# A change to a kernel

A Trainium2 kernel in raw Bass. Each change is traced through the code before it is run; then its result is given, and at the end why.

## The inputs

From the reference program:

~~~python
kernel_name = 'mk_perceiver_d1_seqx_r4_138c11'
~~~

The reference program's inputs, by name, type and shape:

~~~text
x: float32 [32, 64, 256]
ctx_1024: float32 [32, 1601, 256]
L0_xattn_Wq: float32 [256, 256]
L0_xattn_bq: float32 [256]
L0_xattn_Wk: float32 [256, 256]
L0_xattn_bk: float32 [256]
L0_xattn_Wv: float32 [256, 256]
L0_xattn_bv: float32 [256]
L0_xattn_Wp: float32 [256, 256]
L0_xattn_bp: float32 [256]
L0_attn_attn_circuit_params: float32 [16, 16]
L0_attn_ffn_circuit_params: float32 [16]
L0_attn_w1: float32 [1024, 16]
L0_attn_b1: float32 [1024]
L0_attn_w2: float32 [256, 1024]
L0_attn_b2: float32 [256]
L0_attn_gamma1: float32 [256]
L0_attn_beta1: float32 [256]
L0_attn_gamma2: float32 [256]
L0_attn_beta2: float32 [256]
L0_ffn_sg: float32 [704, 256]
L0_ffn_su: float32 [704, 256]
L0_ffn_sd: float32 [256, 704]
L0_ffn_rg: float32 [7, 704, 256]
L0_ffn_ru: float32 [7, 704, 256]
L0_ffn_rd: float32 [7, 256, 704]
L0_ffn_wr: float32 [7, 256]
L0_ffn_rb: float32 [7]
~~~

## The kernel

This version passes the check below. Parts that the changes do not touch are left out, as marked.

~~~python
import numpy as np
from contextlib import ExitStack
import concourse.bass as bass
from concourse import mybir
F32 = mybir.dt.float32
F32R = mybir.dt.float32r
ALU = mybir.AluOpType
ACT = mybir.ActivationFunctionType
AX = mybir.AxisListType
P = 128
B, SQ, D = 32, 64, 256
SK = 1601
H, HD = 16, 16
NC = D // P
PAIRS = H // 2
KG = 401
QK = 4
KT = 13
W = KT * 32
SKP = QK * W
TILES_A_STEP = 2
NT = B * SQ // P
NH = NC * B
KSTEPS = NC * QK
VSTEPS = -(-KT // TILES_A_STEP)
STEPS = KSTEPS + VSTEPS
K = lambda m, q: ("k", m, q)
V = lambda t: ("v", t)
STEP_ORDER = [K(0, 0), K(0, 1), K(0, 2), K(0, 3), V(0), V(2), K(1, 0), V(4), K(1, 1), K(1, 2), K(1, 3), V(6), V(8), V(10), V(12)]
FIRST_ORDER = [K(0, 0), K(0, 1), K(0, 2), K(0, 3), K(1, 0), K(1, 1), V(0), K(1, 2), K(1, 3), V(2), V(4), V(6), V(8), V(10), V(12)]
# ... lines 31 to 37 stand in the diff
FF = 1024
FC = FF // P
E, EI = 7, 704
EC = -(-EI // P)
NEXP = E + 1
TOK = B * SQ
GT = 4
NG = NT // GT
# ... lines 46 to 48 left out
NBLK = (TOPK * TOK + E * (BR - 1)) // BR
HEAD = TOK // BR // 2
NALL = NBLK + 2 * HEAD
SLOTS = NBLK * BJ
PLACES = (1 + TOPK * NT) * P
ASIDE = 528
COMBINED_IN = {NALL - 3: range(0, 4), NALL - 2: range(4, 9), NALL - 1: range(9, NT)}
# ... lines 56 to 64 stand in the diff
        plan = [[(0, 4), (0, 5), (0, 6)], [(0, 7), (0, 8), (0, 9)], [(0, 10), (0, 11), (0, 12)], [(0, 13), (0, 14), (1, 0), (1, 1)]]
    elif h % 2 == 0:
        plan = [[], [(n + 1, 2), (n + 1, 3), (n + 1, 4)], [(n + 1, 5), (n + 1, 6)], [(n + 1, 7), (n + 1, 8), (n + 1, 9)]]
    else:
        plan = [[], [(n + 1, 10), (n + 1, 11)], [(n + 1, 12), (n + 1, 13)], [(n + 1, 14), (n + 2, 0), (n + 2, 1)]]
    return [[z for z in quarter if z[0] < B] for quarter in plan]
class Chain:
    def __init__(self, eng, sem):
        self.eng, self.sem, self.n = eng, sem, 0
    def __call__(self, ins):
        self.n += 1
        ins.then_inc(self.sem, 1)
# ... lines 77 to 83 stand in the diff
        ps = lambda n, s: ctx.enter_context(nc.psum_tensor(n, s, F32))
        sem = lambda n: ctx.enter_context(nc.semaphore(n))
        with ExitStack() as circuit:
            sbc = lambda n, s, d=F32: circuit.enter_context(nc.sbuf_tensor(n, s, d))
# ... lines 88 to 105 left out
        raw = sb("a_raw", [P, SKP])
        wq_sb = raw[:, 0:NC * D].rearrange("p (k d) -> p k d", k=NC)
        c_hi, c_lo = sb("a_chi", [P, 2, NC, SKP], F32R), sb("a_clo", [P, 2, NC, SKP], F32R)
# ... lines 109 to 115 stand in the diff
        v_of = lambda n: v_odd if n % 2 else v_even
        early = probs[:].rearrange("p s j k -> p (s j k)")
        w_raw = early[:, 0:2 * NC * D].rearrange("p (w k d) -> p w k d", w=2, k=NC)
        first_ctx = early[:, 2 * NC * D:2 * NC * (D + SKP)].rearrange("p (s k c) -> p s k c", s=2, k=NC)
# ... lines 120 to 125 stand in the diff
        bq_sb = sb("q_bq", [P, NC])
        bk_sb, bv_sb = sb("a_bk", [P, NC]), sb("a_bv", [P, NC])
        wp_sb = sb("a_wp", [P, NC, D])
        bp_sb = sb("a_bp", [P, D])
        a_id_sb = sb("a_id", [P, P])
        mark = sb("a_marks", [P, 100])
        tick = sb("a_tick", [P, 1])
        nmax, lowest, bias = sb("a_nmax", [P, 2, HALF * HALF]), sb("a_low", [HALF * HALF, 2, 32]), sb("a_bias", [P, 2, HALF * HALF])
        esum, extra, sums = sb("a_esum", [P, 2, HALF, 4]), sb("a_ex", [P, HALF]), sb("a_sums", [P, 2, HALF, 4])
        sums_in = sb("a_sin", [32, HALF, 4, 32])
        inverse, o_part = sb("a_inv", [32, HALF * 4]), sb("a_op", [P, 2, 4 * SQ])
# ... lines 137 to 139 left out
        ps_s, ps_k0, ps_m, ps_o, ps_k1 = ps("a_pss", [P, HALF, 512]), ps("a_psk", [P, 512]), ps("a_psm", [P, 512]), ps("a_pso", [P, 512]), ps("a_psl", [P, 512])
        step_bank = lambda at: ps_k1 if at % 2 else ps_k0
        x_all_loaded = [sem(f"q_xl{g}") for g in range(3)]
        wq_loaded = sem("q_w_loaded")
        stat_done, aggr_done, rows_var_done, pow_done, norm_done = (
# ... lines 145 to 150 stand in the diff
        kv_filled, kv_copied = sem("a_kvf"), sem("a_kvc")
        s_filled, max_ready, max_turned, max_reduced, max_spread, bias_ready = (
            sem("a_sf"), sem("a_mr"), sem("a_mt"), sem("a_mre"), sem("a_ms"), sem("a_br"))
        exp_done, extra_ready, sums_ready, sums_spread, turned = sem("a_ed"), sem("a_er"), sem("a_sur"), sem("a_sus"), sem("a_tu")
        o_filled, total_filled, inverse_ready, sums_filled, o_copied, o_scaled, o_ready = (
            sem("a_of"), sem("a_tf"), sem("a_iv"), sem("a_suf"), sem("a_oc"), sem("a_os"), sem("a_or"))
        bv_laid, bv_filled, bp_ready = sem("a_bvl"), sem("a_bvf"), sem("a_bpr")
        y_filled, x1_biased, x1_ready, x1_summed, x1_free = sem("a_yf"), sem("a_xb"), sem("a_x1r"), sem("a_x1s"), sem("a_x1f")
        loaded, by_set, expo_set, zero_stored, stored, dv = sem("f_ld"), sem("f_by"), sem("f_es"), sem("f_zs"), sem("f_st"), sem("f_dv")
# ... lines 160 to 163 left out
        x1_loaded = [sem(f"f_xl{g}") for g in range(len(GROUPS))]
        var_done, rstd_done, scale_set, centred = ([sem(f"f_{n}{i}") for i in range(4)] for n in ("vd", "rd", "ss", "ce"))
        rounded, reduced, zeroed, cosines = sem("f_ro"), sem("f_re"), sem("f_hz"), sem("f_co")
        w1_split, q_centred, q_angle, q_cosines, q_ready = sem("f_w1s"), sem("f_qce"), sem("f_qa"), sem("f_qc"), sem("f_qr")
        qt_filled, qt_copied, h_filled, h_copied, f_filled, f_added = sem("f_qf"), sem("f_qtc"), sem("f_hf"), sem("f_hc"), sem("f_ff"), sem("f_fa")
        x2_ready = sem("f_x2")
        xt_filled, xt_copied, l_filled, l_copied = sem("f_xf"), sem("f_xc"), sem("f_lf"), sem("f_lc")
# ... lines 171 to 173 left out
        DVE_ORDER = order(
            "inverse.0 rows.0 scan.0 residual.0 turns.3 scan.1 scale1.0 q_angles.0 residual.1 turns.4 circuit.0 turns.5 scan.2 turns.6 residual.2 last_rows.0 scale1.1 scale1.2 affine.0 "
# ... lines 176 to 193 left out
        POOL_ORDER = order(
            "pow1.0 w1.0 pow1.1 pow1.2 by.0 pow1.3 pow1.4 pow2.0 pow1.5 pow3.0 pow2.1 pow2.2 pow3.1 pow3.2 pow2.3 pow3.3 pow2.4 pow3.4 pow2.5 pow3.5 ")
# ... lines 196 to 207 left out
        tokens = lambda g: slice(g * 512, (g + 1) * 512)
        row_bank = lambda i: (ps_k0[:], ps_m[:], ps_o[:], ps_k1[:])[i % 4]
        @block.sync
        def _(sp):
            def load_ctx(n, k):
                sp.dma_start(raw[:], ctxT[n, :, k, :]).then_inc(ctx_loaded, 16)
# ... lines 214 to 216 left out
            for dst, src in ((a_id_sb[:], ident), (wq_sb, wq), (bq_sb[:], bq), (mark[:], marks)):
# ... lines 218 to 220 left out
            sp.dma_start(w_raw[:, 0], wk).then_inc(w_loaded, 16)
            sp.dma_start(w_raw[:, 1], wv).then_inc(w_loaded, 16)
            sp.dma_start(first_ctx[:, 0], ctxT[0]).then_inc(first_loaded, 16)
            for dst, src in ((bk_sb[:], bk), (bv_sb[:], bv), (wp_sb[:], wp), (bp_sb[:], rows[:, 0])):
                sp.dma_start(dst, src).then_inc(const_loaded, 16)
# ... lines 226 to 237 stand in the diff
                if h % 4 == 1 and t >= 0:
                    sp.wait_ge(x1_summed, 2 * t + 2)
                    sp.dma_start(x1_scr[t], x_t[:]).then_inc(x1_free, 16)
            for h in range(NH - 2):
                period(h)
            sp.wait_ge(kv_filled, STEPS * B)
            for dst, src in ((row[:], rows), (id_sb[:], ident), (b1_sb[:], b1), (w2_sb[:], w2), (wr_sb[:], wr), (rb_sb[:], rb)):
                sp.dma_start(dst, src).then_inc(loaded, 16)
# ... lines 246 to 252 stand in the diff
            sp.wait_ge(o_filled, 2 * B)
            for dst, src in ahead:
                sp.dma_start(dst, src).then_inc(stored, 16)
            sp.wait_ge(zeroed, HEADS_ZERO)
            sp.dma_start(rows_scr[0:P, :], heads[:, NT - 1, :]).then_inc(zero_stored, 16)
            for g in range(len(GROUPS)):
                sp.wait_ge(centred[3], g + 1)
                t0, n = GROUPS[g]
                for k in range(TOPK):
                    r0 = (1 + k * NT + t0) * P
                    sp.dma_start(rows_scr[r0:r0 + n * P, :].rearrange("(t p) d -> p t d", p=P), a[:, tiles(g), :]).then_inc(stored, 16)
            sp.wait_ge(stored, 16 * (len(ahead) + TOPK * len(GROUPS)))
        @block.gpsimd
        def _(pool):
            def ctx_high(n, k, src):
                nc.gpsimd.tensor_tensor(out=tick[:], in0=tick[:], in1=tick[:], op=ALU.mult).then_inc(ticked, 1)
                nc.gpsimd.tensor_copy(c_hi[:, n % 2, k], src).then_inc(ctx_hi_done, 1)
            def ctx_low(n, k, src):
                pool.wait_ge(ctx_hi_done, NC * (n - 1) + k + 1)
                for q in range(QK):
                    cols = slice(q * W, (q + 1) * W)
# ... lines 274 to 284 stand in the diff
                pool.wait_ge(exp_done, HALF * (at + 1))
                if h > 1 and i == 0:
# ... lines 287 to 293 stand in the diff
                pool.wait_ge(inverse_ready, h + 1)
                if h > 0:
                    pool.wait_ge(sums_filled, h)
                nc.gpsimd.tensor_tensor(out=sums_in[:].rearrange("p j q b -> p (j q) b"),
                                        in0=inverse[:].unsqueeze(2).to_broadcast([32, 4 * HALF, 32]),
                                        in1=mark[0:32, DIAG].unsqueeze(1).to_broadcast([32, 4 * HALF, 32]), op=ALU.mult).then_inc(sums_spread, 1)
            def gather(h):
# ... lines 301 to 303 left out
                nc.gpsimd.tensor_tensor(out=o_part[:, h % 2, 0:P], in0=o_part[:, h % 2, 0:P], in1=o_part[:, h % 2, P:2 * P], op=ALU.mult).then_inc(o_scaled, 1)
# ... lines 305 to 307 left out
                nc.gpsimd.tensor_tensor(out=oT[:, m, SQ * b:SQ * (b + 1)], in0=o_part[:, h % 2, 0:SQ], in1=o_part[:, h % 2, SQ:2 * SQ], op=ALU.add).then_inc(o_ready, 1)
# ... lines 309 to 316 left out
            for g in range(NG):
# ... lines 318 to 328 left out
            def period(h):
# ... lines 330 to 335 left out
                if n + 2 < B:
# ... lines 337 to 341 left out
                if n + 2 < B:
# ... lines 343 to 346 left out
                if k == 1 and n + 2 < B:
# ... lines 348 to 351 left out
            nc.gpsimd.memset(x1_ex[:], -0.5).then_inc(expo_set, 1)
            def angles_by(n, span):
                pool.wait_ge(x1_summed, 2 * span.stop)
                nc.gpsimd.tensor_scalar(x1_by[:, 1, span], x1_mv[:, span, 0], -1.0 / (2.0 * np.pi), None, ALU.mult).then_inc(by_set, 1)
                nc.gpsimd.tensor_scalar(x1_rs[:, span], x1_mv[:, span, 1], EPS, None, ALU.add).then_inc(by_set, 1)
                pool.wait_ge(expo_set, 1)
                pool.wait_ge(by_set, 6 * n + 2)
                nc.gpsimd.tensor_tensor(out=x1_rs[:, span], in0=x1_rs[:, span], in1=x1_ex[:, span], op=ALU.pow).then_inc(by_set, 1)
                pool.wait_ge(by_set, 6 * n + 3)
                nc.gpsimd.tensor_scalar(x1_by[:, 0, span], x1_rs[:, span], 1.0 / (2.0 * np.pi), None, ALU.mult).then_inc(by_set, 1)
                nc.gpsimd.tensor_tensor(out=x1_by[:, 1, span], in0=x1_by[:, 1, span], in1=x1_rs[:, span], op=ALU.mult).then_inc(by_set, 1)
                pool.wait_ge(by_set, 6 * n + 5)
                nc.gpsimd.tensor_scalar(x1_by[:, 1, span], x1_by[:, 1, span], 0.25, None, ALU.add).then_inc(by_set, 1)
            pool.wait_ge(x1_free, 16 * (NT - 2) + 1)
            pool.wait_ge(ctx_split, NC * (B - 1))
            pool.wait_ge(kv_filled, STEPS * (B - 1))
            for i in range(len(GROUPS) - 1):
                pool.dma_start(x1[:, tiles(i), :], x1_scr[tiles(i)].rearrange("t p d -> p t d")).then_inc(x1_loaded[i], 16)
# ... lines 370 to 375 left out
            pool.wait_ge(kv_filled, STEPS * B)
# ... lines 377 to 389 left out
            for i in range(KNOWN_IN, NT - 2):
                last = nc.gpsimd.tensor_scalar(u[:, i, :], x1[:, i, :], x1_by[:, 0, i:i + 1], x1_by[:, 1, i:i + 1], ALU.mult, ALU.add)
            last.then_inc(centred[0], 1)
            less_extra(NH - 1, 1)
# ... lines 394 to 399 stand in the diff
            gather(NH - 2)
            add_bias(NT - 1)
            spread_sums(NH - 1)
            pool.wait_ge(turned, HALF * NH)
# ... lines 404 to 416 left out
            for stage, g in POOL_ORDER:
                if stage == "w1":
# ... lines 419 to 427 left out
        def _(act):
            def exponentials(h, i, some=range(HALF)):
                at = HALF * h + i
# ... lines 431 to 437 stand in the diff
            def copy_bias(h):
                act.wait_ge(max_spread, h + 1)
                nc.scalar.copy(bias[:, h % 2, :], ps_m[:, P:P + HALF * HALF]).then_inc(bias_ready, 1)
# ... lines 441 to 446 left out
            def copy_steps(steps):
                for n, s in steps:
                    at = STEPS * n + s
                    act.wait_ge(kv_filled, at + 1)
                    kind, *of = order_of(n)[s]
                    if kind == "k":
                        m, q = of
                        if n > 0:
                            act.wait_ge(s_filled, HALF * HALF * (NC * (n - 1) + m + 1))
                        nc.scalar.activation(keys[:, m, q * KG:(q + 1) * KG], step_bank(at)[:, 0:KG], ACT.Identity, bias=bk_sb[:, m:m + 1]).then_inc(kv_copied, 1)
                    else:
# ... lines 458 to 460 left out
                        if t < KT - 1:
                            nc.scalar.copy(v_of(n)[:, t:t + 2, :], step_bank(at)[:].rearrange("p (t d) -> p t d", t=2)).then_inc(kv_copied, 1)
                        else:
                            nc.scalar.activation(v_of(n)[:, t, :], step_bank(at)[:, 0:D], ACT.Identity, scale=mark[:, KEPT]).then_inc(kv_copied, 1)
            def copy_rows(g):
                for k in range(NC):
                    i = NC * g + k
                    act.wait_ge(q_rows_filled, i + 1)
                    nc.scalar.copy(rowsT[:, k, tokens(g)], row_bank(i)).then_inc(q_rows_copied, 1)
            def queries(g):
                act.wait_ge(wq_loaded, 64)
# ... lines 472 to 478 stand in the diff
                act.wait_ge(x1_loaded[group_of[i]], 32 if i == UNITS - 1 else 16)
                if 2 * i + 1 >= KNOWN_IN:
                    act.wait_ge(kv_filled, STEPS * B)
                for t in range(2 * i, 2 * i + 2):
                    last = nc.scalar.activation(u[:, t, :], x1[:, t, :], ACT.Identity, bias=x1_by[:, 1, t:t + 1], scale=x1_by[:, 0, t:t + 1])
# ... lines 484 to 534 left out
            act.wait_ge(kv_filled, STEPS * B)
            def centre(g, n, out, src):
# ... lines 537 to 540 left out
                for i in each(g):
                    last = nc.scalar.activation(out[:, i, cols], src[:, i, cols], ACT.Identity, bias=shift[:, i:i + 1], scale=rstd[:, i:i + 1])
                last.then_inc(centred[n], 1)
            for stage, g in ACT_ORDER:
# ... lines 545 to 547 left out
                elif stage == "table":
                    nc.scalar.activation(first_sin[:], x1_ex[:, 0:1], ACT.Sin)
                elif stage == "centre_q":
                    act.wait_ge(scale_set[1], g + 1)
                    for i in each(g):
                        last = nc.scalar.activation(a[:, i, 0:HD], t[:, i, 0:HD], ACT.Identity, bias=shift[:, i:i + 1], scale=rstd[:, i:i + 1])
                    last.then_inc(q_centred, 1)
                elif stage == "angle":
                    angles(units_to(g) - 1)
                elif stage == "cos":
# ... lines 558 to 563 left out
                elif stage == "centre1":
                    centre(g, 1, a, t)
                elif stage == "q_cos":
# ... lines 567 to 570 left out
                elif stage == "exp_table":
                    nc.scalar.activation(first_exp[:], x1_ex[:, 0:1], ACT.Exp)
                elif stage == "copy_q":
# ... lines 574 to 579 left out
                elif stage == "relu":
                    i, j, g = g, g % FC, g // FC
                    n = GROUPS[g][1]
                    if j == 0 and g == 0:
                        act.wait_ge(o_filled, 2 * B)
# ... lines 585 to 589 left out
                    nc.scalar.activation(hT[:, g % 2, j, 0:n * P], ps_h[:, i % 2, 0:n * P], ACT.Relu, bias=b1_sb[:, j:j + 1]).then_inc(h_copied, 1)
                elif stage == "centre2":
                    centre(g, 2, a, c)
                elif stage == "centre3":
                    centre(g, 3, a, x1)
                elif stage == "copy_x":
# ... lines 596 to 600 left out
        def _(dve):
            def take_scores(h, i):
                at = HALF * h + i
# ... lines 604 to 615 stand in the diff
                nc.vector.tensor_reduce(lowest[:, h % 2, :], ps_m[0:HALF * HALF, 0:P].rearrange("u (g b) -> u b g", g=QK), AX.X, ALU.min).then_inc(max_reduced, 1)
# ... lines 617 to 625 stand in the diff
                    dve.wait_ge(sums_spread, h)
                nc.vector.reciprocal(inverse[:], ps_s[0:32, 0, W:W + 4 * HALF]).then_inc(inverse_ready, 1)
            def residual(t):
                dve.wait_ge(x1_biased, t + 1)
# ... lines 630 to 634 left out
                nc.vector.bn_aggr(out=x1_mv[:, t, :], in_=x_stats[:]).then_inc(x1_summed, 1)
# ... lines 636 to 645 left out
            def normalise_rows(g):
                dve.wait_ge(pow_done, g + 1)
                for t in range(GT * g, GT * (g + 1)):
                    nc.vector.tensor_scalar(x_sb[:, t, :], x_sb[:, t, :], rows_mv[:, t, 0:1], rows_rstd[:, t:t + 1],
                                            ALU.subtract, ALU.mult).then_inc(norm_done, 1)
# ... lines 651 to 680 left out
            def period(h):
                for i in range(HALF):
                    taken = (h + 1, i + 1) if i < HALF - 1 else (h + 2, 0)
                    if i == 2 and h > 0:
                        if h + 1 < NH:
                            dve.wait_ge(s_filled, HALF * (HALF * (h + 1) + 3) + 1)
# ... lines 687 to 695 left out
                    if h == NH - 1:
                        for z in TURNS_IN[i]:
                            if z == 0:
                                dve.wait_ge(s_filled, HALF * HALF * NH)
# ... lines 700 to 706 left out
            def v(ins):
                ch(ins)
# ... lines 709 to 717 left out
            def shift_of(g, n):
                dve.wait_ge(rstd_done[n], g + 1)
                nc.vector.scalar_tensor_tensor(out=shift[:, tiles(g)], in0=mv[:, tiles(g), 0], scalar=-1.0, in1=rstd[:, tiles(g)],
                                               op0=ALU.mult, op1=ALU.mult).then_inc(scale_set[n], 1)
            def many(z, g, width=D):
                return z.unsqueeze(1).to_broadcast([P, GROUPS[g][1], width])
            for stage, g in DVE_ORDER:
# ... lines 725 to 727 left out
                elif stage == "last_rows":
                    residual(NT - 1)
                elif stage == "turns":
                    round_turns(g)
                    leave_turns(g)
                elif stage == "round":
                    round_turns(units_to(g) - 1)
                elif stage == "reduce":
                    leave_turns(units_to(g) - 1)
                elif stage == "rows":
                    dve.wait_ge(loaded, 16 * 7)
                    dve.wait_ge(sums_ready, HALF * NH)
                    ch(nc.vector.tensor_tensor(ffn_row[:], row[:, B1, :], row[:, FB, :], ALU.add))
                    ch(nc.vector.tensor_scalar(q_row[:, 0, :], row[:, G1, 0:HD], 1.0 / (2.0 * np.pi), None, ALU.mult))
                    ch(nc.vector.tensor_scalar(q_row[:, 1, :], row[:, B1, 0:HD], 1.0 / (2.0 * np.pi), 0.25, ALU.mult, ALU.add))
                    ch.wait()
                elif stage == "scan":
                    dve.wait_ge(cosines, g + 1)
                    v(nc.vector.tensor_tensor_scan(f(t), f(c), f(heads), 0.0, ALU.mult, ALU.add))
                elif stage == "residual":
                    v(nc.vector.scalar_tensor_tensor(out=f(t), in0=f(u), scalar=2.0 * np.pi, in1=f(t), op0=ALU.mult, op1=ALU.add))
                    sums(g, 1, t)
                elif stage in ("scale1", "scale2", "scale3"):
                    shift_of(g, int(stage[-1]))
                elif stage == "q_angles":
# ... lines 753 to 757 left out
                    v(nc.vector.tensor_tensor(z(qx), a[:, tiles(g), 0:HD], many(q_row[:, 0, :], g, HD), ALU.mult))
# ... lines 759 to 761 left out
                elif stage == "affine":
                    dve.wait_ge(centred[1], g + 1)
                    v(nc.vector.tensor_tensor(t[:, tiles(g), :], a[:, tiles(g), :], many(row[:, G1, :], g), ALU.mult))
                    affine_done[g] = ch(nc.vector.tensor_tensor(t[:, tiles(g), :], t[:, tiles(g), :], many(ffn_row[:], g), ALU.add))
                elif stage == "circuit":
                    n = GROUPS[g][1]
                    dve.wait_ge(q_cosines, g + 1)
                    v(nc.vector.tensor_tensor_scan(f(qs), f(qc), f(q_heads), 0.0, ALU.mult, ALU.add))
                    v(nc.vector.tensor_copy(qt[:, tiles(g), 0:3:2, :], qs[:, tiles(g), :].unsqueeze(2).to_broadcast([P, n, 2, HD])))
                    nc.vector.tensor_tensor(qt[:, tiles(g), 1, :], qs[:, tiles(g), :], qt[:, tiles(g), 0, :].bitcast(F32), ALU.subtract).then_inc(q_ready, 1)
                elif stage == "add":
# ... lines 773 to 776 left out
                elif stage == "sums":
                    dve.wait_ge(f_added, units_to(g))
                    sums(g, 2, c)
                elif stage == "second":
                    dve.wait_ge(centred[2], g + 1)
                    z = lambda y: y[:, tiles(g), :]
                    v(nc.vector.tensor_tensor(z(a), z(a), many(row[:, G2, :], g), ALU.mult))
# ... lines 784 to 791 left out
        def _(pe):
# ... lines 793 to 796 left out
            def step(n, s):
                at = STEPS * n + s
                if at > 1:
                    pe.wait_ge(kv_copied, at - 1)
                if s == 0 and n > 0:
                    pe.wait_ge(ctx_split, NC * n)
                bank, slot = step_bank(at), n % 2
# ... lines 804 to 809 left out
                else:
                    for t in range(of[0], min(of[0] + TILES_A_STEP, KT)):
# ... lines 812 to 814 left out
            def scores(h, i):
                n, m = h // 2, h % 2
                at = HALF * h + i
                e, r = quads(h)[i]
                if i == 0:
                    pe.wait_ge(q_owned, 2 * n + 2)
                    last_step = max(z for z, of in enumerate(order_of(n)) if of[0] == "k" and of[1] == m)
                    pe.wait_ge(kv_copied, STEPS * n + last_step + 1)
                if at == 0:
                    pe.wait_ge(q_ready_all, NC * NG)
                for j in range(HALF):
                    if at > 0:
                        pe.wait_ge(max_ready, HALF * (at - 1) + j + 1)
                    for g in range(QK):
                        mm = nc.tensor.matmul(ps_s[32 * g:32 * g + 32, j, 0:KG], q_own[32 * j:32 * j + 32, n % 2, m, e, 32 * r:32 * r + 32],
                                              keys[32 * j:32 * j + 32, m, g * KG:(g + 1) * KG], start=True, stop=True)
                    mm.then_inc(s_filled, 1)
# ... lines 832 to 842 left out
            def weigh(h):
                n, m = h // 2, h % 2
                pe.wait_ge(turned, HALF * (h + 1))
                pe.wait_ge(kv_copied, STEPS * (n + 1))
                if h > 0:
                    pe.wait_ge(o_copied, h)
                for t in range(KT):
# ... lines 850 to 856 stand in the diff
                pe.wait_ge(max_ready, min(HALF * (HALF * (h + 2) + 2) + 1, HALF * HALF * NH))
                nc.tensor.matmul(ps_s[0:32, 0, W:W + 4 * HALF], mark[:, DIAG], sums[:, h % 2].rearrange("p j q -> p (j q)"),
                                 start=True, stop=True).then_inc(total_filled, 1)
            def spread(h):
                pe.wait_ge(sums_spread, h + 1)
                for j in range(HALF):
                    for e in range(2):
                        mm = nc.tensor.matmul(ps_o[32 * j:32 * j + 32, P + SQ * e:P + SQ * (e + 1)], mark[0:32, PARITY[e]],
# ... lines 865 to 881 left out
            def project_in(g):
                pe.wait_ge(q_rows_copied, NC * (g + 1))
                for m in range(NC):
                    i = g * NC + m
                    if i >= 4:
                        pe.wait_ge(q_ready_all, i - 3)
                    for k in range(NC):
                        mm = nc.tensor.matmul(ps_s[:, i % 4, :], wq_sb[:, k, m * P:(m + 1) * P],
                                              rowsT[:, k, tokens(g)], start=(k == 0), stop=(k == NC - 1))
# ... lines 891 to 948 left out
            for stage, g in PE_ORDER:
# ... lines 950 to 955 left out
                elif stage == "project":
                    project_out(NT - 1)
                elif stage == "turn_q":
# ... lines 959 to 967 left out
                elif stage == "expand":
# ... lines 969 to 978 left out
                elif stage == "contract":
                    at = group_of[g]
                    if g % 2 == 0 or group_of[g - 1] != at:
                        pe.wait_ge(h_copied, FC * (at + 1))
# ... lines 983 to 1009 left out
def experts(nc, out_stored, rows_scr, ys_scr, wgu, wd, acc, id_sb, gu_raw, d_raw, tri_sb, cnt_sb, lg, out):
    with ExitStack() as ctx:
        sb = lambda n, s, d=F32: ctx.enter_context(nc.sbuf_tensor(n, s, d))
        ps = lambda n, s: ctx.enter_context(nc.psum_tensor(n, s, F32))
        sem = lambda n: ctx.enter_context(nc.semaphore(n))
# ... lines 1015 to 1046 left out
        gu_loaded, d_loaded, rows_loaded, rows_gathered = ([sem(f"e_{n}{s}") for s in range(2)] for n in ("gl", "dl", "rl", "rg"))
        dv, exp_in, exp_done, taken_ready, ranks_filled, ranks_read, ids_ready, ticked = (
            sem("e_dv"), sem("e_ei"), sem("e_ed"), sem("e_tr"), sem("e_rf"), sem("e_rr"), sem("e_ir"), sem("e_tk"))
        high_hot, high_values, low_hot_ready, value_ready, table_filled, table_split, table_ready = (
            sem("e_hh1"), sem("e_hv"), sem("e_lh"), sem("e_vr"), sem("e_tf"), sem("e_ts"), sem("e_tbr"))
        gu_hi_done, gu_split, d_hi_done, d_split = sem("e_gh"), sem("e_gs"), sem("e_dh"), sem("e_ds")
        x_filled, x_hi_done, x_split = sem("e_xf"), sem("e_xh"), sem("e_xs")
        gu_filled, silu_done, h_done, h_hi_done, h_split = sem("e_gf"), sem("e_sd"), sem("e_hd"), sem("e_hh"), sem("e_hs")
        y_filled, y_copied, y_added = sem("e_yf"), sem("e_yc"), sem("e_ya")
        y_stored = [sem(f"e_ys{s}") for s in range(2)]
        fetched_loaded, half_combined, combined, stored = [sem(f"e_ga{q}") for q in range(NG)], sem("e_hc"), sem("e_co"), out_stored
# ... lines 1058 to 1073 left out
        def _(sp):
            def load_rows(b, s):
                r0 = P + BR * (b if b < HEAD else b - NBLK)
                for j in range(BJ):
                    sp.dma_start(xb[:, s, j, :], rows_scr[r0 + j * P:r0 + (j + 1) * P, :]).then_inc(rows_loaded[s], 16)
# ... lines 1079 to 1116 left out
            sp.wait_ge(stored, 16 * NG)
        @block.gpsimd
        def _(pool):
            def split_d(w, s, nth):
# ... lines 1121 to 1124 left out
                nc.gpsimd.tensor_tensor(out=tick[:], in0=tick[:], in1=tick[:], op=ALU.mult).then_inc(ticked, 1)
# ... lines 1126 to 1132 left out
            def gather_rows(b):
                pool.wait_ge(x_filled, b - 1)
                for j in range(BJ):
                    i = BJ * (b - HEAD) + j
                    nc.gpsimd.indirect_dma_start(xb[:, b % 2, j, :], None, rows_scr, bass.IndirectOffsetOnAxis(x_at[:, i:i + 1], 0)).then_inc(rows_gathered[b % 2], 16)
# ... lines 1138 to 1145 left out
            nc.gpsimd.tensor_tensor(out=values[:, :, 0:SLOTS], in0=values[:, :, SLOTS:].bitcast(F32),
                                    in1=iota[:, 1:1 + KT2].unsqueeze(2).to_broadcast([P, KT2, SLOTS]), op=ALU.mult).then_inc(high_values, 1)
# ... lines 1148 to 1160 left out
        def _(dve):
# ... lines 1162 to 1174 left out
            def gate(b, s, c):
# ... lines 1176 to 1179 left out
                nc.vector.tensor_tensor(hidden(s, c), up, silu[0:P if c < EC - 1 else REST, c % 2, :], ALU.mult).then_inc(h_done, 1)
# ... lines 1181 to 1187 left out
            def combine(t):
                dve.wait_ge(fetched_loaded[t // GT], 16 * TOPK)
                for k in range(TOPK):
                    ins = nc.vector.scalar_tensor_tensor(out=acc[:, t, :], in0=fetched[:, t, k, :], scalar=wgt[:, k, t:t + 1],
                                                         in1=acc[:, t, :], op0=ALU.mult, op1=ALU.add)
                    if k == 0:
                        ins.then_inc(half_combined, 1)
                        dve.wait_ge(half_combined, t + 1)
                ins.then_inc(combined, 1)
# ... lines 1197 to 1325 left out
        def _(act):
# ... lines 1327 to 1354 left out
            def body(it):
                for s in range(2):
# ... lines 1357 to 1366 left out
                    if b == 1:
                        act.wait_ge(high_values, 1)
                        nc.scalar.activation(values[:, :, SLOTS:], values[:, :, SLOTS:].bitcast(F32), ACT.Identity, scale=lane).then_inc(value_ready, 1)
# ... lines 1370 to 1391 left out
        def _(pe):
# ... lines 1393 to 1424 left out
            def down(b, s):
# ... lines 1426 to 1428 left out
                elif shared(b - 2):
# ... lines 1430 to 1433 left out
                for j in range(BJ):
                    for c in range(EC):
                        if j == 0:
                            pe.wait_ge(h_split, EC * b + c + 1)
                        out, rows = ps_y[:, s, j * D:(j + 1) * D], slice(j * P, (j + 1) * P)
                        if c < EC - 1:
                            three(out, [z[:, s, c, rows] for z in (h_hi, h_lo)], [z[:, w, c, :] for z in (d_hi, d_lo)], c == 0, False)
                        else:
                            nc.tensor.matmul(out, h_hi[:, s, c, rows], d_lo[:, w, c, :], start=False, stop=False)
                            mm = nc.tensor.matmul(out, h_hi[:, s, c, rows], d_hi[:, w, c, :], start=False, stop=True)
# ... lines 1444 to 1477 left out
def build(nc, ins, out):
    def scratch(name, shape):
        return nc.dram_tensor(name, shape, F32, kind="Internal").ap()
    x1_scr = scratch("x1_scr", [NT - 1, P, D])
    rows_scr, ys_scr = scratch("rows_scr", [PLACES, D]), scratch("ys_scr", [PLACES + SLOTS * P, D])
# ... lines 1483 to 1489 stand in the diff
    import concourse.bacc as bacc
    from concourse.bass_utils import run_bass_kernel_spmd as run
    a = {k: np.asarray(v) for k, v in inputs.items()}
# ... lines 1493 to 1495 left out
    ctx = np.concatenate([ctx[:, :SK - 1].reshape(B, QK, KG - 1, D), np.broadcast_to(ctx[:, None, SK - 1:], (B, QK, 1, D))], axis=2)
    ctx = np.pad(ctx, ((0, 0), (0, 0), (0, W - KG), (0, 0))).reshape(B, QK, KT, 32, D).transpose(0, 2, 1, 3, 4).reshape(B, SKP, D)
    at = np.arange(P)
# ... lines 1499 to 1507 left out
    data = {
        "x": a["x"].reshape(NT, P, D),
        "ctxT": ctx.transpose(0, 2, 1).reshape(B, NC, P, SKP).transpose(0, 2, 1, 3),
        "wq": chunked(a["L0_xattn_Wq"].T), "bq": a["L0_xattn_bq"].reshape(NC, P).T,
        "wk": chunked(a["L0_xattn_Wk"].T), "bk": a["L0_xattn_bk"].reshape(NC, P).T,
        "wv": chunked(a["L0_xattn_Wv"].T), "bv": a["L0_xattn_bv"].reshape(NC, P).T,
        "wp": chunked(a["L0_xattn_Wp"].T),
        "rows": wide(np.stack([a["L0_xattn_bp"], a["L0_attn_gamma1"], a["L0_attn_beta1"], a["L0_attn_b2"],
                               a["L0_attn_gamma2"], a["L0_attn_beta2"]])),
        "w1": np.tile(a["L0_attn_w1"].T, (3, 1)), "b1": a["L0_attn_b1"].reshape(FC, P).T, "w2": chunked(a["L0_attn_w2"].T),
        "wr": chunked(a["L0_ffn_wr"].T), "rb": wide(a["L0_ffn_rb"]),
# ... lines 1519 to 1523 left out
        "ident": np.eye(P, dtype=np.float32),
        "marks": np.concatenate([(at // HD % 2)[:, None] == np.arange(2), (at % 32)[:, None] == np.arange(32), (at >= 32)[:, None],
                                 ((at % 32 < 16) | (at == 16))[:, None], np.broadcast_to(np.arange(64) // 16 % 2 == np.arange(64) // 32, (P, 64))], axis=1).astype(np.float32),
    }
    nc = bacc.Bacc("TRN2", target_bir_lowering=False, num_devices=1)
    ins = {}
    for name in data:
        data[name] = np.ascontiguousarray(data[name])
        ins[name] = nc.dram_tensor("in_" + name, data[name].shape, mybir.dt.from_np(data[name].dtype), kind="ExternalInput").ap()
    out = nc.dram_tensor("out", (NT, P, D), F32, kind="ExternalOutput").ap()
    build(nc, ins, out)
    r = run(nc, [{"in_" + k: v for k, v in data.items()}], core_ids=[0])
    return r.results[0]["out"].reshape(B, SQ, D)
~~~

## The check

Each version is built for the chip and then run in the instruction-level simulator with its race detector on. The run must end, and the outputs must be finite and agree with the reference within bounds. A version can fail by a data race, a semaphore race, a deadlock, NaN or inf, wrong values, a read of memory that it has not written, or a refusal by the build. The simulator fills memory that was never written with NaN and refuses most reads of bytes that still belong to an earlier tile. The race detector takes semaphore waits and drains, with what follows from them, as order. Queue order serves between TensorE's matmuls and transposes, except in the row-tile case below; on another engine it does not order a compute instruction's write after an earlier compute instruction's read, whatever the distance. It also counts as data races, when nothing orders them, two engines on one PSUM bank and 32-partition quadrant, reads included; two matmuls from different row tiles of one tiling mode into one bank and quadrant; and two Pool instructions in which different Q7 cores both read or both write the same 16 partitions, the cores being counted from each operand's start partition. A wait on an engine's compute instruction covers its earlier compute instructions. Most reads of SBUF or PSUM bytes last written under another tensor's name are refused, padding included.

## Change 1, to the kernel above

~~~diff
--- before.py
+++ after.py
@@ -31,7 +31,8 @@
 FIRST_STEPS = QK
 order_of = lambda n: STEP_ORDER if n else FIRST_ORDER
 HALF = PAIRS // NC
-RING, TURNED = 6, 5
+RING, TURNED = 7, 6
+LAST_FIRST = 3
 OWN, DIAG, EXTRA, KEPT, PARITY = slice(0, 2), slice(2, 34), slice(34, 35), slice(35, 36), (slice(36, 68), slice(68, 100))
 SCALE = float(HD) ** 0.5
 EPS = 1e-5
@@ -56,9 +57,11 @@
 TWO_PI_PARTS = (6.28125, 2.0 * np.pi - 6.28125)
 ROUND = 12582912.0
 def quads(h):
-    return ((1, 1), (0, 0), (0, 1), (1, 0)) if h % 2 else ((0, 0), (0, 1), (1, 0), (1, 1))
+    return ((1, 0), (1, 1), (0, 0), (0, 1)) if h % 2 else ((0, 0), (0, 1), (1, 0), (1, 1))
 def turned_slot(h, i):
-    return 4 if h % 2 and i == 0 else i
+    return (4, 5, 2, 3)[i] if h % 2 else i
+def ring_slot(at):
+    return (at + LAST_FIRST) % RING
 def steps_in(h):
     n = h // 2
     if h < 0:
@@ -77,7 +80,7 @@
         return self.n
     def wait(self, n=None):
         self.eng.wait_ge(self.sem, self.n if n is None else n)
-def attention_and_circuit(nc, ctxT, x, wq, bq, wk, bk, wv, bv, wp, rows, ident, marks, x1_scr, x1_mv, x1_by, x1_rs, x1_ex, w1, b1, w2, wr, rb, rows_scr,
+def attention_and_circuit(nc, ctxT, x, wq, bq, wk, bk, wv, bv, wp, rows, ident, marks, q_scr, x1_scr, x1_mv, x1_by, x1_rs, x1_ex, w1, b1, w2, wr, rb, rows_scr,
                           wgu, wd, tri, counts):
     with ExitStack() as ctx:
         sb = lambda n, s, d=F32: ctx.enter_context(nc.sbuf_tensor(n, s, d))
@@ -109,7 +112,7 @@
         w_hi, w_lo = sb("a_whi", [P, 2, NC, D], F32R), sb("a_wlo", [P, 2, NC, D], F32R)
         keys = sb("a_keys", [P, NC, QK * KG])
         v_even = sb("a_v0", [P, KT, D])
-        q_all, q_own = sb("a_q", [P, NC, TOK]), sb("a_qown", [P, 2, NC, 2, SQ])
+        q_in, q_own = sb("a_q", [P, NC, SQ]), sb("a_qown", [P, 2, NC, 2, SQ])
         probs = sb("a_probs", [P, RING, HALF, W])
         pT = sb("a_pT", [P, TURNED, HALF, W])
         v_odd = sb("a_v1", [P, KT, D])
@@ -120,6 +123,7 @@
         unset = early[:, 2 * NC * (D + SKP):]
         rows_in = pT[:].rearrange("p s j k -> p (s j k)")
         x_sb = rows_in[:, 0:NT * D].rearrange("p (t d) -> p t d", d=D)
+        q_early = rows_in[:, 0:NT * D].rearrange("p (b m s) -> p b m s", m=NC, s=SQ)
         rowsT = rows_in[:, NT * D:NT * D + NC * TOK].rearrange("p (k t) -> p k t", k=NC)
         rows_stats, rows_mv = sb("q_stats", [P, NT, 6]), sb("q_mv", [P, NT, 2])
         rows_vare, rows_expo, rows_rstd = sb("q_vare", [P, NT]), sb("q_expo", [P, NT]), sb("q_rstd", [P, NT])
@@ -145,6 +149,7 @@
             sem("q_stat"), sem("q_aggr"), sem("q_var"), sem("q_pow"), sem("q_norm"))
         q_rows_filled, q_rows_copied, q_filled, q_ready_all, q_owned = (
             sem("q_tf"), sem("q_tc"), sem("q_qf"), sem("q_qr"), sem("q_qo"))
+        q_stored, q_loaded = sem("q_st"), sem("q_ld")
         w_loaded, w_hi_done, ctx0_hi_done, ctx0_split = sem("a_wl"), sem("a_wh"), sem("a_c0"), sem("a_c0s")
         const_loaded, first_loaded, ctx_loaded, x_loaded = sem("a_cl"), sem("a_fl"), sem("a_ctxl"), sem("a_xl")
         w_split, ctx_hi_done, ctx_split, cleared, ticked = sem("a_ws"), sem("a_ch"), sem("a_cs"), sem("a_bz"), sem("a_tk")
@@ -226,12 +231,19 @@
             sp.wait_ge(first_loaded, 16)
             sp.dma_start(first_ctx[:, 1], ctxT[1]).then_inc(first_loaded, 16)
             sp.wait_ge(q_filled, NC * NG)
+            for g in range(NG):
+                sp.wait_ge(q_ready_all, NC * (g + 1))
+                sp.dma_start(q_scr[:, 8 * g:8 * g + 8], q_early[:, 8 * g:8 * g + 8].rearrange("p b m s -> p b (m s)")).then_inc(q_stored, 16)
+            sp.wait_ge(q_stored, 16 * NG)
             def period(h):
                 n, k = h // 2, h % 2
                 t = h // 4 - 1
                 if h % 4 == 0 and t >= 0:
                     sp.wait_ge(x1_free, 16 * t + 1)
                     sp.dma_start(x_t[:], x[t]).then_inc(x_loaded, 16)
+                if k == 0 and n + 2 < B:
+                    sp.wait_ge(q_owned, 2 * (n + 2))
+                    sp.dma_start(q_in[:].rearrange("p m s -> p (m s)"), q_scr[:, n + 2]).then_inc(q_loaded, 16)
                 if n + 2 < B:
                     sp.wait_ge(ctx_split, NC * (n + 1) + k)
                     load_ctx(n + 2, k)
@@ -246,7 +258,7 @@
             sp.wait_ge(x1_free, 16 * (NT - 1) + 1)
             sp.dma_start(x_t[:], x[NT - 1]).then_inc(x_loaded, 16)
             sp.dma_start(x1[:, NT - 2, :], x1_scr[NT - 2]).then_inc(x1_loaded[group_of[-1]], 16)
-            sp.wait_ge(s_filled, HALF * HALF * NH)
+            sp.wait_ge(turned, HALF * (NH - 1))
             sp.dma_start(w1_raw, w1).then_inc(loaded, 16)
             sp.wait_ge(x1_summed, 2 * NT)
             sp.dma_start(x1[:, NT - 1, :], x_t[:]).then_inc(x1_loaded[group_of[-1]], 16)
@@ -274,11 +286,15 @@
                     last = nc.gpsimd.tensor_tensor(out=c_lo[:, n % 2, k, cols], in0=src[:, cols], in1=c_hi[:, n % 2, k, cols].bitcast(F32), op=ALU.subtract)
                 last.then_inc(ctx_split, 1)
             def own_queries(n):
-                pool.wait_ge(q_ready_all, NC * (n // 8 + 1))
+                if n < 2:
+                    pool.wait_ge(q_ready_all, NC)
+                else:
+                    pool.wait_ge(q_loaded, 16 * (n - 1))
+                rows_of = q_early[:, n] if n < 2 else q_in[:]
                 if n > 1:
                     pool.wait_ge(s_filled, HALF * HALF * NC * (n - 1))
                 for e in range(2):
-                    nc.gpsimd.tensor_scalar(q_own[:, n % 2, :, e, :], q_all[:, :, n * SQ:(n + 1) * SQ], mark[:, e:e + 1], None, ALU.mult).then_inc(q_owned, 1)
+                    nc.gpsimd.tensor_scalar(q_own[:, n % 2, :, e, :], rows_of, mark[:, e:e + 1], None, ALU.mult).then_inc(q_owned, 1)
             def less_extra(h, i):
                 at = HALF * h + i
                 e, r = quads(h)[i]
@@ -287,7 +303,7 @@
                     pool.wait_ge(total_filled, h - 1)
                 if at > 0:
                     pool.wait_ge(sums_ready, at)
-                nc.gpsimd.tensor_scalar(extra[:], probs[:, at % RING, :, KG - 1], mark[:, EXTRA], None, ALU.mult).then_inc(extra_ready, 1)
+                nc.gpsimd.tensor_scalar(extra[:], probs[:, ring_slot(at), :, KG - 1], mark[:, EXTRA], None, ALU.mult).then_inc(extra_ready, 1)
                 pool.wait_ge(extra_ready, at + 1)
                 nc.gpsimd.tensor_tensor(out=sums[:, h % 2, :, 2 * e + r], in0=esum[:, h % 2, :, 2 * e + r], in1=extra[:], op=ALU.subtract).then_inc(sums_ready, 1)
             def spread_sums(h):
@@ -394,6 +410,7 @@
             spread_sums(NH - 2)
             pool.wait_ge(s_filled, HALF * HALF * NH)
             pool.wait_ge(o_filled, NC * (B - 1))
+            pool.wait_ge(turned, HALF * (NH - 1))
             nc.gpsimd.memset(c[:].rearrange("p t (h d) -> p (t h) d", d=HD)[:, :, 0], 0.0).then_inc(zeroed, 1)
             less_extra(NH - 1, 2)
             less_extra(NH - 1, 3)
@@ -431,7 +448,7 @@
                 e, r = quads(h)[i]
                 act.wait_ge(bias_ready, h + 1)
                 for j in some:
-                    z = probs[:, at % RING, j, 0:KG]
+                    z = probs[:, ring_slot(at), j, 0:KG]
                     at_bias = HALF * i + j
                     nc.scalar.activation(z, z, ACT.Exp, bias=bias[:, h % 2, at_bias:at_bias + 1], scale=-1.0,
                                          accum_out=esum[:, h % 2, j, 2 * e + r:2 * e + r + 1]).then_inc(exp_done, 1)
@@ -472,7 +489,7 @@
                 for m in range(NC):
                     i = NC * g + m
                     act.wait_ge(q_filled, i + 1)
-                    nc.scalar.activation(q_all[:, m, tokens(g)], ps_s[:, i % 4, :], ACT.Identity, bias=bq_sb[:, m:m + 1]).then_inc(q_ready_all, 1)
+                    nc.scalar.activation(q_early[:, 8 * g:8 * g + 8, m, :], ps_s[:, i % 4, :].rearrange("p (b s) -> p b s", s=SQ), ACT.Identity, bias=bq_sb[:, m:m + 1]).then_inc(q_ready_all, 1)
             def angles(i):
                 if i == 0 or i == UNITS - 1:
                     act.wait_ge(by_set, 6 if i == 0 else 12)
@@ -604,12 +621,12 @@
                 if at >= RING:
                     dve.wait_ge(sums_ready, at - RING + 1)
                     dve.wait_ge(turned, at - RING + 1)
-                elif at == 2:
+                elif at == 0:
                     dve.wait_ge(ctx_split, NC)
                 for j in range(HALF):
                     at_max = HALF * i + j
                     dve.wait_ge(s_filled, HALF * at + j + 1)
-                    nc.vector.tensor_scalar(probs[:, at % RING, j, 0:KG], ps_s[:, j, 0:KG], -SCALE, None,
+                    nc.vector.tensor_scalar(probs[:, ring_slot(at), j, 0:KG], ps_s[:, j, 0:KG], -SCALE, None,
                                             ALU.mult, ALU.min, accum_out=nmax[:, h % 2, at_max:at_max + 1]).then_inc(max_ready, 1)
             def reduce_max(h):
                 dve.wait_ge(max_turned, h + 1)
@@ -617,9 +634,12 @@
             def turn(h, i):
                 at = HALF * h + i
                 dve.wait_ge(exp_done, HALF * (at + 1))
-                if i == 1 and h > 0:
+                if i == 2 and h > 0:
                     dve.wait_ge(o_filled, h)
-                nc.vector.transpose(pT[:, turned_slot(h, i)].rearrange("p j k -> p (j k)"), probs[:, at % RING].rearrange("p j k -> p (j k)")).then_inc(turned, 1)
+                if h == 0 and i == 0:
+                    dve.wait_ge(q_stored, 16 * NG)
+                    dve.wait_ge(q_owned, 4)
+                nc.vector.transpose(pT[:, turned_slot(h, i)].rearrange("p j k -> p (j k)"), probs[:, ring_slot(at)].rearrange("p j k -> p (j k)")).then_inc(turned, 1)
             def invert(h):
                 dve.wait_ge(total_filled, h + 1)
                 if h > 0:
@@ -850,7 +870,7 @@
                     for j in range(HALF):
                         p = HALF * m + j
                         mm = nc.tensor.matmul(ps_o[32 * j:32 * j + 32, 0:P], v_of(n)[:, t, 32 * p:32 * p + 32],
-                                              pT[:, h % 2:h % 2 + HALF, j, 32 * t:32 * t + 32], start=(t == 0), stop=(t == KT - 1))
+                                              pT[:, 2 * (h % 2):2 * (h % 2) + HALF, j, 32 * t:32 * t + 32], start=(t == 0), stop=(t == KT - 1))
                 mm.then_inc(o_filled, 1)
             def total(h):
                 pe.wait_ge(sums_ready, HALF * (h + 1))
@@ -1483,7 +1503,7 @@
     with nc.semaphore("out_stored") as out_stored, nc.sbuf_tensor("x1_mv", [P, NT, 2], F32) as x1_mv, nc.sbuf_tensor("x1_by", [P, 2, NT], F32) as x1_by, \
          nc.sbuf_tensor("x1_rs", [P, NT], F32) as x1_rs, nc.sbuf_tensor("x1_ex", [P, NT], F32) as x1_ex:
         kept = attention_and_circuit(nc, ins["ctxT"], ins["x"], ins["wq"], ins["bq"], ins["wk"], ins["bk"], ins["wv"], ins["bv"], ins["wp"],
-                              ins["rows"], ins["ident"], ins["marks"], x1_scr, x1_mv, x1_by, x1_rs, x1_ex, ins["w1"], ins["b1"], ins["w2"], ins["wr"], ins["rb"],
+                              ins["rows"], ins["ident"], ins["marks"], scratch("q_scr", [P, B, NC * SQ]), x1_scr, x1_mv, x1_by, x1_rs, x1_ex, ins["w1"], ins["b1"], ins["w2"], ins["wr"], ins["rb"],
                               rows_scr, ins["wgu"], ins["wd"], ins["tri"], ins["counts"])
         experts(nc, out_stored, rows_scr, ys_scr, ins["wgu"], ins["wd"], *kept, out)
 def kernel(**inputs):
~~~

### Trace

1. The hunks, in order.
 - Constants: `RING` 6→7, `TURNED` 5→6, new `LAST_FIRST = 3`.
 - `quads` for odd h; `turned_slot` and new `ring_slot`: indices into `pT` and `probs`.
 - Signature: `q_scr`, DRAM [128, 32, 128].
 - `q_all` [P,2,2048] becomes `q_in` [P,2,64]; `q_early` is a view of `pT`.
 - Semaphores `q_stored`, `q_loaded`.
 - SP: four stores to `q_scr`, one load per context into `q_in`; the `w1_raw` wait goes from `s_filled` 1024 to `turned` 252.
 - Pool: `own_queries` takes its source from `q_early` or `q_in`; `less_extra` uses `ring_slot`; the `c` memset gains `turned` 252.
 - Act: exponentials use `ring_slot`; queries write `q_early`.
 - DVE: the `ctx_split` wait moves from at 2 to at 0; the `o_filled` wait moves from i 1 to i 2; first-turn waits are added.
 - PE: the `pT` slice in `weigh`. `build`: the scratch tensor.

2. Space. A slot is 4·416·4 = 6656 bytes. `probs` and `pT` gain 13312 together; `q_all` 16384 becomes 512, a loss of 15872. The net is −2560 bytes, so SBUF does not overflow. Addresses do move: `probs` starts 15872 lower, `pT` 9216 lower, later tensors 2560 lower.

3. Does writing `q_early` overwrite live `x_sb`? Both cover elements 0:4096 of `pT`. Act writes `q_early[:, 8 * g:8 * g + 8, m, :]`, elements 1024g to 1024g+1023, the same bytes as `x_sb` tiles 4g to 4g+3. Act first waits `q_filled`. That projection waited `q_rows_copied, NC * (g + 1)`, whose copies waited `q_rows_filled`, so PE has finished reading group g. `rowsT` starts at 4096 and is untouched. Output and PSUM view are both [128, 8, 64], fp32. Closed.

4. The stores. For g = 0..3 SP waits `q_ready_all` 2, 4, 6, 8 and stores [128, 8, 128] to matching columns of `q_scr`. The four share `q_stored`, but every wait is for the full 64, and the Trainium skill's DMA page says only the full count means that data has landed. Act's eight increments depend on nothing SP does later, because SP was already waiting for `q_filled` 8.

5. The loads. SP period 0 waits `q_owned` 4, loads context 2, giving `q_loaded` 16; `own_queries(2)` waits 16·(2−1) = 16. Period 2 waits `q_owned` 6, then loads context 3 to 32; `own_queries(3)` waits 32. Last: n = 29 waits 62 and loads 31 to 480; `own_queries(31)` waits 480. Each load follows the previous read, so `q_in` has no overwrite race and the semaphore no shared flight. All `q_scr` reads follow `sp.wait_ge(q_stored, 16 * NG)`.

6. Can SP's `q_owned` wait close a cycle? `own_queries(n + 1)` needs `s_filled` 32n, the scores of contexts up to n−1, and a load from SP period 2n−2. Neither needs SP period 2n. The call sites in Pool's `period` are left out. The printed conditions form no cycle; `if k == 1 and n + 2 < B:` fits a call one period before the wait.

7. First overwrite of `q_early`: turn(0,0) writes slot 0. DVE waits `q_stored` 64 and `q_owned` 4, so the stores and own_queries(0), (1) have finished. `rowsT` occupies 4096 to 8191, slots 2 to 4; its PE readers precede all scores, and every turn follows scores and exponentials. Closed.

8. Turned order. Odd h writes i = 0..3 to slots 4, 5, 2, 3 with quads (1,0), (1,1), (0,0), (0,1). `weigh` reads 2:6, hence (0,0), (0,1), (1,0), (1,1), the even order. `esum` and `sums` index by 2e+r, which follows.

9. Does moving the `o_filled` wait to i == 2 expose slots? At h = 1, i 0 and 1 write slots 4, 5, unread by weigh(0). At h = 2, i 0 and 1 write slots 0, 1, last read by weigh(0), covered by turn(1,2)'s wait for `o_filled` 1. Slots 2, 3 are shared by neighbours and written after the wait. At h = 63 the same holds. Closed.

10. Ring start. At 0..6 take slots 3, 4, 5, 6, 0, 1, 2. Context 1's view is 4352 to 7679, slots 2 to 4, so at 0 and 1 need it split: `elif at == 0: dve.wait_ge(ctx_split, NC)` comes first. Slots 0 to 2 hold weights and context 0 and are now taken later than before; scores(0,0) already follows K(0,0..3), which consumes all of context 0. `unset` grows to 7680:11648, so the new slot's padding columns 401 to 415 lie in it. Its memset is left out. If it covers the view and precedes the Pool splits, the earlier `ctx_split` wait orders it too.

11. Ring reuse. At 7 waits `sums_ready` 1 and `turned` 1, the use of at 0 in slot 3. At 255 waits 249, through at 248, slot 6; 255+3 = 258 and 258 mod 7 = 6. Correct. A take at 4h+i+5 needs turns through 4h+i−2, fewer than with six slots.

12. The tail. Head 63 has slots 3, 4, 5, 6; head 62 has 6, 0, 1, 2. What used to lie over the last 15872 bytes of `q_all`'s address range may now lie over slots 0 to 2. The `c` memset waits `turned` 252, and Pool earlier passed `less_extra(NH - 1, 1)`, whose `sums_ready` 253 wait finishes head 62's reads. For Pool and DVE this closes. That wait is no deadlock: turn(62,3) needs nothing from the later `less_extra(NH - 1, 2)`.

13. `w1_raw`: does replacing the `s_filled` wait drop an order? take(63,3) stands at i = 2 of DVE period 62, presumably before turn(62,3), and waited `s_filled` 1024; `turned` 252 then carries that order. But Pool also reads column 400 of slots 0 to 2 in `less_extra(62, 1..3)`, and `turned` 252 with at 255's `sums_ready` 249 covers only at 248. If `w1_raw` lies over those columns, a data race is possible. The definition of `w1_raw` and the circuit tensors' addresses are left out, so neither overlap nor safety can be shown.

14. Weighing. Every printed index and count closes. The riskiest new access is the first transpose over `q_early`, closed by `dve.wait_ge(q_stored, 16 * NG)` and `dve.wait_ge(q_owned, 4)`. The open risk is the shifted overlay at the tail, chiefly `w1_raw` against Pool's reads, a data race if it exists. With the new tail waits and slot rotation fitted to that overlay, a pass is somewhat more likely.

Verdict before the run: it passes the check (chance of passing: 60 in 100).

### Result

The version failed with a data race.

~~~text
RaceCondition: Single-core race (core 0)
WRITE(f_a) without proper synchronization with prior op READ(a_probs) which is Pool instruction #1163, but this WRITE is only synchronized with Pool instructions through #1156. The current op is SDMA packets on HWDGE queue of SP (qSPDynamicHW) engines 0,1,2,3,4,5,6,7,8,9,10,11,12,13,14,15 (#147 on engine 0).
Prior Instruction I-2850 :  PL TensorScalarPtr wait:S[a_sur]>=250 out=[dt.float32@a_ex_set:[[4, 128], [1, 4]]] in=[dt.float32@a_probs_set+2064:[[11648, 128], [416, 4]], dt.float32@a_marks_set+34:[[100, 128], [1, 1]]] op0=AluOpType.mult reverse0=False op1=AluOpType.bypass reverse1=False apply_transpose=False is_tensor_scalar_addr=False is_scalar_tensor_tensor=False is_tensor_tensor_scan=False negate_second_output=False  update:S[a_er]++1
Current Instruction I-329 :  SP DMACopy wait:S[a_tu]>=252 out=[dt.float32@f_a_set+2048:[[4096, 48], [1, 1024]]] in=[dt.float32@in_w1_set:[[1024, 48], [1, 1024]]] queue=qSPDynamicHW mode=Copy oob_is_err=True cce_op=AluOpType.bypass single_packet=False ant_dge_precooked=True  update:S[f_ld]+=16
~~~

## Trying a fix

Step 13 found this fault. SP's `w1_raw` DMA, a WRITE(f_a), waits for a_tu 252. Pool's read at a_probs+2064 is slot 1, column 400, with a_sur 250: `less_extra(62, 2)`. The repair must order it and `less_extra(62, 3)`, slot 2, before the DMA: `sums_ready` 252.

~~~diff
--- before.py
+++ after.py
@@ -260,4 +260,5 @@
             sp.dma_start(x1[:, NT - 2, :], x1_scr[NT - 2]).then_inc(x1_loaded[group_of[-1]], 16)
             sp.wait_ge(turned, HALF * (NH - 1))
+            sp.wait_ge(sums_ready, HALF * (NH - 1))
             sp.dma_start(w1_raw, w1).then_inc(loaded, 16)
             sp.wait_ge(x1_summed, 2 * NT)
~~~

`sums_ready` 252 follows every Pool read of `probs` for head 62, and `turned` 252 still covers the transposes. Pool's later increments wait for the earlier count, so the new wait adds no semaphore race. Pool passes 252 before anything printed that needs `w1_raw`, so a deadlock is unlikely. The main risk is another tail writer, in a left-out line, whose tensor now lies over slots 0 to 2 and has no such wait. Chance of passing: 72 in 100.

The patched version passed the check.

The run confirms that the missing order was Pool's, and it shows no second fault; the patched version was not run on a chip. The added wait cures the fault and keeps the whole change. "The repair must order it and `less_extra(62, 3)`" says too much: the message requires `less_extra(62, 2)`, for which 251 would do, and whether `w1_raw` reaches slot 2 rests on left-out lines.

## Why change 1 failed

A semaphore orders only what its counted increments follow, as the message and the code show. `turned` is incremented by transposes that wait `exp_done`, so 252 of them say nothing direct about Pool.

Before the change these bytes were likely `q_all`. With `q_own`'s 2048 bytes between, the start of the reported read is 10816 bytes past `q_all`'s start, inside its 16384. Its last reader, `own_queries(31)`, precedes the scores counted by `s_filled` 1024.

A chip can be harmed: the Trainium skill's architecture page calls unsynchronised access to one memory a real hazard, and w1 data read for `extra` would spoil `sums`. Whether timing makes it happen was not run.

The trace in hindsight. Step 13 reached the pair but left it open because `w1_raw`'s definition is not printed; step 14 then assumed the new waits were "fitted to that overlay".

The printed code said more. Replacing `s_filled` by `sp.wait_ge(turned, HALF * (NH - 1))` makes sense mainly if `w1_raw` now lies over head 62's `probs`, whose readers after the exponentials are the transpose and Pool's `less_extra`. The wait names only the first. `w1` has `FF` = 1024 columns against a ring row of 416, so any such window wholly inside the ring contains column 400 of at least two rows. Of head 62's slots, only slot 6 was covered. That should have put the race above a pass.

Step 12 is also wrong in a number: with `q_own` between, `q_all`'s old range meets slots 0 to 2 in its last 13824 bytes, not 15872. Its Pool argument for the `c` memset holds, and the patched version passed with that memset unchanged.

To carry over. When a buffer moves under a later overlay and a wait is swapped to suit, list every engine that reads or writes the old bytes and check that the wait, directly or through what it follows, covers each one's last access; here `turned` counted the transposes but not Pool's `less_extra`.
